# A change to a kernel

A Trainium2 kernel in raw Bass. Each change is traced through the code before it is run; then its result is given, and at the end why.

## The inputs

The reference program's inputs, by name, type and shape:

~~~text
L0_attn_x: float32 [2, 512, 512]
L0_attn_w_q: float32 [512, 512]
L0_attn_w_k: float32 [512, 512]
L0_attn_w_v: float32 [512, 512]
L0_attn_w_o: float32 [512, 512]
L0_ffn_gate_w: float32 [1376, 512]
L0_ffn_up_w: float32 [1376, 512]
L0_ffn_down_w: float32 [512, 1376]
L0_ffn_gate_scale: float32 []
L0_ffn_up_scale: float32 []
L0_ffn_down_scale: float32 []
L1_attn_in_proj_w: float32 [18560, 512]
L1_attn_conv_w: float32 [10240, 1, 4]
L1_attn_conv_b: float32 [10240]
L1_attn_dt_bias: float32 [128]
L1_attn_A_log: float32 [128]
L1_attn_D: float32 [128]
L1_attn_norm_w: float32 [8192]
L1_attn_out_w: float32 [512, 8192]
L1_ffn_lora_A: float32 [8, 16, 512]
L1_ffn_lora_B: float32 [8, 512, 16]
L1_ffn_W: float32 [512, 512]
L1_ffn_bias: float32 [512]
L1_ffn_lora_weights: float32 [8]
~~~

## The kernel

This version passes the check below. Parts that the changes do not touch are left out, as marked.

~~~python
from contextlib import ExitStack
import concourse.bass as bass
import numpy as np
from concourse import mybir
F32 = mybir.dt.float32
F32R = mybir.dt.float32r
ALU = mybir.AluOpType
ACT = mybir.ActivationFunctionType
AX = mybir.AxisListType
P = 128
B, L, D = 2, 512, 512
T = B * L
KT = D // P
NH, DK = 32, 16
HQ = 4
NQUAD = NH // HQ * B
NPRE = KT + 1
NB = 4
KSTACK = 48
NIT = NQUAD // NB
HALF = 64
PAIRED = (0, 2, 1, 3)
FF = 1376
FT = -(-FF // P)
PER = 3
H, HP, N, G = 128, 64, 128, 8
INTER = H * HP
CONV = INTER + 2 * G * N
CS = 128
# ... lines 30 to 32 left out
CU = HU * HP // P
# ... lines 34 to 36 left out
ENTRIES = ["B", "C", "g0", "x0", "x1", "g1", "g2", "x2", "x3", "g3", "products", "turn B",
# ... lines 38 to 54 left out
def after(eng, sem, value):
    if not isinstance(value, int) or value > 0:
        eng.wait_ge(sem, value)
class Feed:
    def __init__(self, nc, ctx, name, slots, raw_slots, used, side="left", home=None):
        self.slots, self.raw_slots, self.used = slots, raw_slots, used
        self.begun = 0
        self.raw = home
        if home is None:
            self.raw = ctx.enter_context(nc.sbuf_tensor(f"{name}_raw", [P, raw_slots, 512], F32, side=side))
        self.hi = ctx.enter_context(nc.sbuf_tensor(f"{name}_hi", [P, slots, 512], F32R, side=side))
        self.lo = ctx.enter_context(nc.sbuf_tensor(f"{name}_lo", [P, slots, 512], F32R, side=side))
        self.arrived = [ctx.enter_context(nc.semaphore(f"{name}_arrived{s}")) for s in range(raw_slots)]
        self.hi_done = ctx.enter_context(nc.semaphore(f"{name}_hi_done"))
        self.lo_done = ctx.enter_context(nc.semaphore(f"{name}_lo_done"))
# ... lines 70 to 93 left out
    def split_lo(self, dve, base, n, scale=None):
        dve.wait_ge(self.hi_done, base + (n + 1))
        hi = self.hi[:, n % self.slots, :].bitcast(F32)
        src = self.raw[:, n % self.raw_slots, :]
        lo = self.lo[:, n % self.slots, :]
# ... lines 99 to 103 left out
def product(pe, out, whi, wlo, xhi, xlo, start, stop):
    pe.matmul(out, wlo, xhi, start=start, stop=False)
    pe.matmul(out, whi, xlo, start=False, stop=False)
    return pe.matmul(out, whi, xhi, start=False, stop=stop)
# ... lines 108 to 130 left out
def emit_first_norm(nc, c, x_load, x, xhi, xlo, feed, ps):
    with ExitStack() as ctx:
        sem = lambda n: ctx.enter_context(nc.semaphore(f"ln0_{n}"))
        stats_done, var_done, std_done, rstd_done, normed, turned, hi_done, lo_done = map(
            sem, "stats_done var_done std_done rstd_done normed turned hi_done lo_done".split())
        x_in = [sem(f"x_in{t}") for t in range(NTOK)]
        sb = lambda n, s: ctx.enter_context(nc.sbuf_tensor(f"ln0_{n}", s, F32))
# ... lines 138 to 142 left out
        tokens = lambda t: slice(t * CS, (t + 1) * CS)
        @block.sync
        def _(sp):
            for t in range(NTOK):
                sp.dma_start(x[:, t, :], x_load[tokens(t), :]).then_inc(x_in[t], 16)
            feed.begin_load(sp)
        @block.tensor
        def _(pe):
            for t in range(NTOK):
                pe.wait_ge(normed, t + 1)
                after(pe, lo_done, t - slots + 1)
                for k in range(KT):
                    mm = pe.transpose(ps[:, t % slots, k, :], x[:, t, k * P:(k + 1) * P], c.ident[:])
                mm.then_inc(turned, 1)
        @block.scalar
        def _(act):
            for t in range(NTOK + 2):
# ... lines 160 to 163 left out
                if t >= 2:
                    act.wait_ge(turned, t - 1)
                    act.activation(xhi[:, :, tokens(t - 2)], ps[:, (t - 2) % slots, :, :], ACT.Copy
                                   ).then_inc(hi_done, 1)
            feed.begin_hi(act)
        @block.vector
        def _(dve):
            def moments(t):
                dve.wait_ge(x_in[t], 16)
# ... lines 173 to 175 left out
            def normalise(t):
# ... lines 177 to 179 left out
                dve.tensor_scalar(x[:, t, :], x[:, t, :], mv[:, t, 0:1], rs[:, t:t + 1], ALU.subtract, ALU.mult
                                  ).then_inc(normed, 1)
            def low(t):
                dve.wait_ge(hi_done, t + 1)
                dve.tensor_tensor(xlo[:, :, tokens(t)], ps[:, t % slots, :, :],
                                  xhi[:, :, tokens(t)].bitcast(F32), ALU.subtract).then_inc(lo_done, 1)
            for t in range(NTOK + 2):
                if t < NTOK:
                    moments(t)
                if 1 <= t <= NTOK:
                    normalise(t - 1)
                if t >= 2:
                    low(t - 2)
# ... lines 193 to 207 stand in the diff
        self.nm = sb("nm", [P, 2, HQ * 4])
    def clear(self, pool):
        pool.memset(self.ks[:].bitcast(F32), 1.0).then_inc(self.cleared, 1)
        pool.memset(self.vs[:], 1.0).then_inc(self.cleared, 1)
    def stack(self, sp, c, it, i):
        n = it * NB + i
        after(sp, self.key_sum, (n - NB + 1) * 16)
        r = it * P + i // 2 * 64
        for row, dst, side, part in ((0, self.qs, 0, 0), (1, self.qs, 0, 0), (2, self.qs, 0, 1),
                                     (0, self.ks, 1, 0), (1, self.ks, 1, 1), (2, self.ks, 1, 0)):
            for half in range(2):
                src = c.qk_rows[part, side, bass.ds(r + half * 2 * DK, 2 * DK), i % 2 * L:(i % 2 + 1) * L]
                at = half * HALF + row * DK
                sp.dma_start(dst[at:at + DK, i, :, :].bitcast(F32),
                             src.rearrange("(h d) t -> d h t", h=2)).then_inc(self.stacked[i], 16)
    def row_step(self, pe, rows, it, i, u, deep):
# ... lines 224 to 228 left out
        for half in range(2):
            at = slice(half * HALF, half * HALF + KSTACK)
            mm = pe.matmul(rows[:, u % deep, half, :], self.qs[at, i, u // 4, qt * P:(qt + 1) * P],
                           self.ks[at, i, u // 4, :], start=True, stop=True)
        mm.then_inc(self.row_sum, 1)
# ... lines 234 to 247 left out
def emit_qkv(nc, c, w, xhi, xlo, st, feed, tile_done):
    with ExitStack() as ctx:
        sem = lambda n: ctx.enter_context(nc.semaphore(f"qkv_{n}"))
        qk_h, qk_l, v_sum, v_out = map(sem, "qk_h qk_l v_sum v_out".split())
        NR = 3
        parts_out = [sem(f"parts_out{i}") for i in range(NR)]
        qk_hi = ctx.enter_context(nc.sbuf_tensor("qk_hi", [P, NR, T], F32R))
        qk_lo = ctx.enter_context(nc.sbuf_tensor("qk_lo", [P, NR, T], F32R))
        ps = ctx.enter_context(nc.psum_tensor("qkv_ps", [P, 3, B, L], F32))
        pv = ctx.enter_context(nc.psum_tensor("qkv_pv", [P, 2, 512], F32))
# ... lines 258 to 260 left out
        v, S = st.v, feed.slots
        @block.gpsimd
        def _(pool):
            st.clear(pool)
        @block.sync
        def _(sp):
            def parts(n):
                sp.wait_ge(qk_l, n + 1)
                for part, src in enumerate((qk_hi, qk_lo)):
                    sp.dma_start(c.qk_dram[part, n % 2 * KT + n // 2], src[:, n % NR, :].bitcast(F32)
                                 ).then_inc(parts_out[n % NR], 16)
                if n == 1:
                    for s in parts_out[0:2]:
                        sp.wait_ge(s, 32)
                    sp.wait_ge(st.cleared, 2)
                    for i in range(NB - 1):
                        st.stack(sp, c, 0, i)
# ... lines 278 to 287 left out
        def _(pe):
            for n in range(nqk):
                s = n % S
                pe.wait_ge(feed.lo_done, n + 1)
                if n >= 3:
                    pe.wait_ge(qk_l, n - 2)
                for b in range(B):
                    for k in range(KT):
                        mm = product(pe, ps[:, n % 3, b, :], feed.hi[:, s, k * P:(k + 1) * P],
                                     feed.lo[:, s, k * P:(k + 1) * P], xhi[:, k, b * L:(b + 1) * L],
                                     xlo[:, k, b * L:(b + 1) * L], k == 0, k == KT - 1)
                mm.then_inc(tile_done, 1)
            for t in range(NTOK):
                if t >= 2:
                    pe.wait_ge(v_out, t - 1)
                for k in range(KT):
                    if t == 0:
                        pe.wait_ge(feed.lo_done, nqk + k + 1)
                    s = (nqk + k) % S
                    mm = product(pe, pv[:, t % 2, :], xhi[:, k, t * P:(t + 1) * P],
                                 xlo[:, k, t * P:(t + 1) * P], feed.hi[:, s, :], feed.lo[:, s, :],
                                 k == 0, k == KT - 1)
                mm.then_inc(v_sum, 1)
                if t == 0:
                    pe.wait_ge(qk_l, nqk)
                for u in (2 * t, 2 * t + 1):
                    st.row_step(pe, ps, 0, u // 8, u % 8, 2)
        @block.scalar
        def _(act):
            def hi(n):
                act.wait_ge(tile_done, n + 1)
                after(act, parts_out[n % NR], n // NR * 32)
                act.activation(qk_hi[:, n % NR, :], ps[:, n % 3, :, :].rearrange("p b t -> p (b t)"),
                               ACT.Copy, scale=scale[n]).then_inc(qk_h, 1)
            for n in range(3 * KT):
                if n >= feed.begun:
                    feed.split_hi(act, 0, n, n // feed.raw_slots)
                if n >= S:
                    hi(n - S)
            for t in range(NTOK):
                act.wait_ge(v_sum, t + 1)
                act.activation(v[:, t, :], pv[:, t % 2, :], ACT.Copy).then_inc(v_out, 1)
        @block.vector
        def _(dve):
            def lo(n):
                dve.wait_ge(qk_h, n + 1)
                dve.scalar_tensor_tensor(qk_lo[:, n % NR, :], ps[:, n % 3, :, :].rearrange("p b t -> p (b t)"),
                                         scale[n], qk_hi[:, n % NR, :].bitcast(F32),
                                         ALU.mult, ALU.subtract).then_inc(qk_l, 1)
            for n in range(3 * KT):
                if n >= feed.begun:
                    feed.split_lo(dve, 0, n)
                if n >= S:
                    lo(n - S)
            for i in range(2):
# ... lines 343 to 354 stand in the diff
        max_in = [sem(f"max_in{i}") for i in range(NB)]
        sb = lambda n, s, d=F32: ctx.enter_context(nc.sbuf_tensor(f"att_{n}", s, d))
        nmh = sb("nmh", [HQ * 4, 2, P], F32R)
        nml = sb("nml", [HQ * 4, 2, P], F32R)
        pt = sb("pt", [P, 2, HQ, L])
        oe = sb("oe", [P, 2, L])
        scales = sb("scales", [P, 3])
        rows = ctx.enter_context(nc.psum_tensor("att_rows", [P, 1, 2, L], F32))
        keys = ctx.enter_context(nc.psum_tensor("att_keys", [P, 2, L], F32))
        pvs = ctx.enter_context(nc.psum_tensor("att_pv", [P, L], F32))
        ptr = ctx.enter_context(nc.psum_tensor("att_tr", [P, 512], F32))
        gu = ctx.enter_context(nc.psum_tensor("att_gu", [P, B, L], F32))
        block = ctx.enter_context(nc.Block())
        STEPS = NB * 8
# ... lines 369 to 379 stand in the diff
            body(0, False)
            with eng.Fori(1, NIT - 1) as it:
                body(it, False)
            body(NIT - 1, True)
        def step(it, i, d):
            return it + (i + d) // NB, (i + d) % NB
        @block.gpsimd
        def _(pool):
            def stage(it, i):
                n = it * NB + i
                after(pool, pv_step, (n - 1) * NC)
                src = v[:, i % 2 * NC:(i % 2 + 1) * NC, bass.ds(it * P + i // 2 * 64, 64)]
                pool.tensor_copy(vs[:, i % 2, :, :, 0:DK],
                                 src.rearrange("p t (h d) -> p t h d", h=HQ)).then_inc(v_staged, 1)
            def body(it, last):
# ... lines 395 to 401 stand in the diff
            sweep(pool, body)
        @block.sync
        def _(sp):
            def neg_max(it, i):
                n = it * NB + i
                sp.wait_ge(neg_lo, n + 1)
                for r, src in ((0, nmh), (1, nml)):
                    for half in range(2):
                        at = half * HALF + KSTACK + r
                        sp.dma_start(qs[at:at + 1, i, :, :].bitcast(F32)
                                     .rearrange("o j (q t) -> o (j q) t", q=4),
                                     src[half * 8:half * 8 + 8, i % 2, :].bitcast(F32)).then_inc(max_in[i], 16)
            def out(it, i):
                n = it * NB + i
                r = it * P + i // 2 * 64
                sp.wait_ge(out_copied, n + 1)
                for j in range(HQ):
                    for k in (1, 0):
# ... lines 420 to 428 stand in the diff
                for i in range(NB):
                    neg_max(it, i)
                    if not (last and i >= 1):
# ... lines 432 to 447 stand in the diff
                n = it * NB + i
                pe.wait_ge(neg_done, n + 1)
                after(pe, neg_lo, n)
                pe.transpose(ptr[0:HQ * 4, 0:P], nm[:, i % 2, :], c.ident[:]).then_inc(neg_t, 1)
            def key_step(it, i, u):
# ... lines 453 to 456 left out
                kt, j = u // HQ, PAIRED[u % HQ]
                at = slice(j // 2 * HALF, j // 2 * HALF + KSTACK + 2)
                pe.matmul(keys[:, u % 2, :], ks[at, i, j % 2, kt * P:(kt + 1) * P],
                          qs[at, i, j % 2, :], start=True, stop=True).then_inc(key_sum, 1)
            def pv(it, i, kt):
                n = it * NB + i
                pe.wait_ge(exp_done, n * 16 + (kt + 1) * HQ)
# ... lines 464 to 466 left out
                for j in range(HQ):
                    mm = pe.matmul(pvs[32 * j:32 * j + 32, :], vs[:, i % 2, kt, j, :],
                                   pt[:, kt % 2, j, :], start=(kt == 0), stop=(kt == NC - 1))
                mm.then_inc(pv_step, 1)
            def gate_up(it, m):
                nn, b, k, p = m // MM, m % MM // (MM // 2), m % (MM // 2) // 3, m % 3
                n = tile(it, nn)
                if k == 0 and p == 0:
                    if b == 0:
                        pe.wait_ge(feed.lo_done, n + 1)
                    after(pe, evac_done, n * 2 + (b - 1))
                whi, wlo = (part[:, nn % feed.slots, k * P:(k + 1) * P] for part in (feed.hi, feed.lo))
                ahi, alo = (part[:, k, b * L:(b + 1) * L] for part in (xhi, xlo))
                mm = pe.matmul(gu[:, b, :], wlo if p == 0 else whi, alo if p == 1 else ahi,
                               start=(k == 0 and p == 0), stop=(k == KT - 1 and p == 2))
                if k == KT - 1 and p == 2:
                    mm.then_inc(half_done if b == 0 else tile_done, 1)
            turn(0, 0)
            def body(it, last):
                for i in range(NB):
# ... lines 487 to 492 stand in the diff
                            turn(*step(it, i, 1))
                        if k == 0 and i > 0:
                            pv(it, i - 1, NC - 1)
                        elif k == 0 and (not isinstance(it, int) or it > 0):
# ... lines 497 to 503 stand in the diff
        @block.vector
        def _(dve):
            def low(it, i):
                n = it * NB + i
                dve.wait_ge(neg_hi, n + 1)
                if not isinstance(it, int) or it > 0 or i >= 2:
                    dve.wait_ge(max_in[(i + 2) % NB], (it + (0 if i < 2 else 1)) * 4 * 16)
                dve.tensor_tensor(nml[:, i % 2, :], ptr[0:HQ * 4, 0:P], nmh[:, i % 2, :].bitcast(F32),
                                  ALU.subtract).then_inc(neg_lo, 1)
            def out(it, i):
                n = it * NB + i
                dve.wait_ge(pv_step, n * NC + NC)
                if i >= 2:
                    dve.wait_ge(out_moved[i % 2], (it * 2 + 1) * 8 * 16)
                elif not isinstance(it, int) or it > 0:
                    dve.wait_ge(out_moved[i % 2], it * 2 * 8 * 16)
                dve.tensor_copy(oe[:, i % 2, :], pvs[:]).then_inc(out_copied, 1)
            def inner(it, nn, b):
                n = tile(it, nn)
                dst = h[:, bass.ds(it * PER + nn // 2, 1), b * L:(b + 1) * L].rearrange("p j t -> p (j t)")
                if nn % 2 == 0:
                    dve.wait_ge(tanh_done, it * (2 * PER) + (nn + b + 1))
                    dve.scalar_tensor_tensor(dst, dst, 1.0, gu[:, b, :], ALU.add, ALU.mult).then_inc(evac_done, 1)
                else:
                    dve.wait_ge(half_done if b == 0 else tile_done, n + 1)
# ... lines 529 to 531 left out
            def body(it, last):
                for i in range(NB):
                    for k in range(8):
                        kk = i * 8 + k
                        if not (last and i >= NB - 2):
                            st.maximum(dve, rows, *step(it, i, 2), k, 1)
                        if k == 1 and i > 0:
                            out(it, i - 1)
                        elif k == 1 and (not isinstance(it, int) or it > 0):
                            out(it - 1, NB - 1)
                        if k == 3 and not (last and i == NB - 1):
# ... lines 543 to 551 stand in the diff
            dve.tensor_tensor(scales[:, 2:3], sc(1), sc(2), ALU.mult).then_inc(scale_set, 1)
            dve.wait_ge(scale_set, 2)
            dve.tensor_tensor(scales[:, 1:2], scales[:, 0:1], scales[:, 2:3], ALU.mult).then_inc(scale_set, 1)
            low(0, 0)
            dve.wait_ge(scale_set, 3)
            sweep(dve, body)
            out(NIT - 1, NB - 1)
        @block.scalar
        def _(act):
            def high(it, i):
                n = it * NB + i
                act.wait_ge(neg_t, n + 1)
                if not isinstance(it, int) or it > 0 or i >= 2:
                    act.wait_ge(max_in[(i + 2) % NB], (it + (0 if i < 2 else 1)) * 4 * 16)
                act.activation(nmh[:, i % 2, :], ptr[0:HQ * 4, 0:P], ACT.Copy).then_inc(neg_hi, 1)
            def exps(it, i, u):
                n = it * NB + i
                kt = u // HQ
                act.wait_ge(key_sum, n * 16 + (u + 1))
                after(act, pv_step, n * NC + (kt - 1))
                act.activation(pt[:, kt % 2, PAIRED[u % HQ], :], keys[:, u % 2, :], ACT.Exp).then_inc(exp_done, 1)
            def gate(it, nn, b):
                n = tile(it, nn)
# ... lines 575 to 582 stand in the diff
                        feed.split_hi(act, it * (2 * PER), nn + 2, it * (2 * PER // feed.raw_slots) + (nn + 2) // feed.raw_slots)
            high(0, 0)
            feed.begin_hi(act)
            act.wait_ge(scale_set, 3)
            def body(it, last):
                for i in range(NB):
                    for u in range(16):
# ... lines 590 to 612 stand in the diff
        mv = sb("mean_var", [P, NTOK, 2])
        rs = sb("rstd", [P, NTOK])
        x1 = h[:, 0:4, :].rearrange("p j t -> p (j t)").rearrange("p (n d) -> p n d", n=NTOK)
        parts = lambda k: ratio if k % 2 == 0 else h[:, 0:2, :]
        xn = h[:, 4, :].rearrange("p (s d) -> p s d", s=2)
        xt = h[:, 5, :].rearrange("p (s k t) -> p s k t", s=2, k=KT)
        ps = ctx.enter_context(nc.psum_tensor("down_ps", [P, NTOK, D], F32))
        block = ctx.enter_context(nc.Block())
        FIRST = 2 * FT
        OUT = FIRST + FT
        tokens = lambda t: slice(t * CS, (t + 1) * CS)
        turned_tile = lambda t: ps[:, t, :].rearrange("p (k n) -> p k n", k=KT)
        @block.sync
        def _(sp):
            def attention(k):
                if k == 1:
                    sp.wait_ge(h_lo_done, 2)
                after(sp, a_lo_done, k - 1)
                for part in range(2):
                    sp.dma_start(parts(k)[:, part, :], c.att_dram[part, k * P:(k + 1) * P, :]
                                 ).then_inc(att_in[k % 2], 16)
            for s in att_moved:
                sp.wait_ge(s, NQUAD // 2 * 2 * HQ * 16)
            attention(0)
            for n in range(FIRST + 5, OUT + KT):
                feed.load(sp, w, W_FFN + n, 0, n)
                if n in (FIRST + 5, FIRST + 7, FIRST + 9):
                    attention((n - FIRST - 3) // 2)
                if n == FIRST + 11:
                    sp.wait_ge(h_lo_done, 7)
                    dt_feed.begin_load(sp)
                    ssm_feed.begin_load(sp)
            sp.wait_ge(a_lo_done, KT)
            sp.wait_ge(h_lo_done, 4)
            sp.dma_start(x1, c.x_rows.rearrange("(n p) d -> p n d", p=P)).then_inc(x_in, 16)
            for t in range(NTOK):
                sp.wait_ge(x_copied, t + 1)
                sp.dma_start(c.x1_dram[:, :, tokens(t)], xt[:, t % 2, :, :]).then_inc(x_out[t % 2], 16)
# ... lines 651 to 653 left out
        def _(pe):
            for k in range(FT):
                n = FIRST + k
                pe.wait_ge(feed.lo_done, n + 1)
                pe.wait_ge(h_lo_done, k + 1)
                q = n % feed.slots
                for t in range(NTOK):
                    mm = product(pe, ps[:, t, :], h_hi[:, k % 2, tokens(t)], h_lo[:, k % 2, tokens(t)],
                                 feed.hi[:, q, :], feed.lo[:, q, :], k == 0, False)
                mm.then_inc(tile_done, 1)
            def turn_norm(t):
                pe.wait_ge(scaled, t + 1)
                for k in range(KT):
                    mm = pe.transpose(turned_tile(t)[:, k, :], xn[:, t % 2, k * P:(k + 1) * P], c.ident[:])
                mm.then_inc(turned, 1)
            def turn_sum(t):
                pe.wait_ge(lo_done, t + 1)
                for k in range(KT):
                    mm = pe.transpose(turned_tile(t)[:, k, :], x1[:, t, k * P:(k + 1) * P], c.ident[:])
                mm.then_inc(x_turned, 1)
            for t in range(NTOK):
                for k in range(KT):
# ... lines 676 to 682 stand in the diff
                    turn_norm(t - 1)
                if t >= 2:
                    turn_sum(t - 2)
            turn_sum(NTOK - 2)
            turn_norm(NTOK - 1)
            turn_sum(NTOK - 1)
# ... lines 689 to 712 stand in the diff
            dt_feed.begin_hi(act)
            ssm_feed.begin_hi(act)
            for t in range(NTOK + 2):
                if 1 <= t <= NTOK:
                    act.wait_ge(turned, t)
                    act.activation(xhi[:, :, tokens(t - 1)], turned_tile(t - 1), ACT.Copy).then_inc(hi_done, 1)
                if t < NTOK:
                    act.wait_ge(var_done, t + 1)
                    act.activation(rs[:, t:t + 1], mv[:, t, 1:2], ACT.Sqrt, bias=c.eps[:, 0:1]
                                   ).then_inc(std_done, 1)
                if t >= 2:
                    act.wait_ge(x_turned, t - 1)
                    after(act, x_out[t % 2], (t - 2) // 2 * 16)
# ... lines 726 to 735 stand in the diff
                part = parts(k)[:, 1, half * 512:(half + 1) * 512]
                dve.reciprocal(part, part).then_inc(recip, 1)
            def divide(k):
                dve.wait_ge(recip, k * 2 + 2)
                num, den = (parts(k)[:, part, :] for part in range(2))
# ... lines 741 to 752 stand in the diff
                    invert(k // 2 - 1, 1)
                    divide(k // 2 - 1)
                if k in (3, 5, 7, 9):
                    a_low(k // 2 - 1)
            def add(t):
                if t == 0:
                    dve.wait_ge(x_in, 16)
                dve.wait_ge(summed, t + 1)
                dve.tensor_tensor(x1[:, t, :], x1[:, t, :], ps[:, t, :], ALU.add).then_inc(added, 1)
                dve.wait_ge(added, t + 1)
# ... lines 763 to 765 left out
            def scale(t):
# ... lines 767 to 770 left out
                dve.tensor_scalar(xn[:, t % 2, :], x1[:, t, :], mv[:, t, 0:1], rs[:, t:t + 1],
                                  ALU.subtract, ALU.mult).then_inc(scaled, 1)
            def low(t):
                dve.wait_ge(hi_done, t + 1)
                dve.tensor_tensor(xlo[:, :, tokens(t)], turned_tile(t), xhi[:, :, tokens(t)].bitcast(F32),
                                  ALU.subtract).then_inc(lo_done, 1)
            for t in range(NTOK):
                add(t)
                if t >= 1:
                    low(t - 1)
                scale(t)
            low(NTOK - 1)
        @block.gpsimd
        def _(pool):
            for n in range(FIRST + 2, OUT):
                feed.split_lo(pool, 0, n)
            for k in range(KT):
                n = OUT + k
                pool.wait_ge(o_hi_done, k + 1)
                pool.tensor_tensor(o_lo[:, k, :], feed.raw[:, n % feed.raw_slots, :], o_hi[:, k, :].bitcast(F32),
                                   ALU.subtract).then_inc(feed.lo_done, 1)
            dt_feed.begin_lo(pool)
            ssm_feed.begin_lo(pool)
def emit_ssm(nc, c, w, xhi, xlo, feed, tile_done, dt_feed, dt_tile):
    with ExitStack() as ctx:
        sem = lambda n: ctx.enter_context(nc.semaphore(f"ssm_{n}"))
        (tap_done, taps, conv_done, x_done, gate_done, turned, xp_done, xw_done,
         seg_done, exp_done, cecl_done, st_done, y_done, states_done, decayed,
         state_done, t2_done, g_done, sq_done, sqa_done, sqs_done, cb_sum, cb_done,
         bt_turned, bt_done, c_copied, var_sum, var_done, var_out) = map(
            sem, (
# ... lines 802 to 805 left out
        dt_act, dt_dve, dt_turned, dt_copied, cum_out, par_out = map(
            sem, "dt_act dt_dve dt_turned dt_copied cum_out par_out".split())
        pre_done, pre_out = sem("pre_done"), sem("pre_out")
        rms_in, rms_sum, rms_std, rms_inv, rms_out = map(sem, "rms_in rms_sum rms_std rms_inv rms_out".split())
# ... lines 810 to 813 left out
        sb = lambda n, s: ctx.enter_context(nc.sbuf_tensor(f"ssm_{n}", s, F32))
# ... lines 815 to 841 left out
        pp = ctx.enter_context(nc.psum_tensor("ssm_pp", [P, 2, B, L], F32))
        p_y = ctx.enter_context(nc.psum_tensor("ssm_py", [P, 2, CU, CS], F32))
        p_state = ctx.enter_context(nc.psum_tensor("ssm_pstate", [P, CU * P], F32))
        p_turn = ctx.enter_context(nc.psum_tensor("ssm_turn", [P, CU * P], F32))
# ... lines 846 to 852 left out
        FIRST = ENTRIES.index("turn B") + 1
        DT_SUM, DT_EXP, DT_TURN = 1, 3, 5
        AHEAD = 2
        AT = [(12,), (13,), (14, 15), (16,), (17,), (18,), (19,), (20,), (21,), (22, 23), (24,),
# ... lines 857 to 1007 left out
        def _(pe):
# ... lines 1009 to 1021 left out
            def entry(g, e):
                g, e = place(g, e)
                slot_free(g, e)
                if is_tile(e):
# ... lines 1026 to 1028 left out
                    for b in range(B):
                        for k in range(KT):
                            mm = product(pe, pp[:, e % 2, b, :], feed.hi[:, q, k * P:(k + 1) * P],
# ... lines 1032 to 1036 left out
                if ENTRIES[e] == "products":
                    pe.wait_ge(x_done, g * NCV + 2)
                    for t in range(NTOK):
                        mm = pe.matmul(dst[:, t, :], bc[:, 0, t * CS:(t + 1) * CS],
                                       bc[:, 1, t * CS:(t + 1) * CS], start=True, stop=True)
                    mm.then_inc(cb_sum, 1)
                else:
                    for t in range(NTOK):
                        mm = pe.transpose(dst[:, t, :], bc[:, 0, t * CS:(t + 1) * CS], c.ident[:])
                    mm.then_inc(bt_turned, 1)
            def turn(g, s):
# ... lines 1048 to 1053 left out
                for ct in range(CU):
                    mm = pe.transpose(p_turn[:, ct * P:(ct + 1) * P],
                                      xc[:, s // NTOK, ct, t * CS:(t + 1) * CS], c.ident[:])
                mm.then_inc(turned, 1)
            def squares(b, unit):
                mm = pe.matmul(p_state[0:32, :], c.ones[:, 0:32], sqs[:, unit, b * L:(b + 1) * L],
                               start=True, stop=True)
                mm.then_inc(var_sum, 1)
            def scan(g, s):
                t, ch = s % NTOK, s % NC
                unit = 1 if s < NTOK else 0
                summed = s >= NTOK or before(g, 0, 1) is not None
# ... lines 1066 to 1084 left out
                for ct in range(CU):
# ... lines 1086 to 1091 left out
                    for r in range(2):
                        h = 2 * ct + r
                        mm = pe.matmul(p_y[r * HP:(r + 1) * HP, s % 2, ct, :], xp[:, s % 2, h * HP:(h + 1) * HP],
# ... lines 1095 to 1097 left out
            for b in range(B):
                for k in range(KT):
                    mm = product(pe, pp[:, 1, b, :], dt_feed.hi[:, 0, k * P:(k + 1) * P],
# ... lines 1101 to 1103 left out
            for e in range(FIRST):
# ... lines 1105 to 1107 left out
                if e == DT_TURN:
                    pe.wait_ge(dt_dve, 5 + NTOK)
                    pe.wait_ge(dt_act, 4 + NTOK)
                    for i in range(6):
# ... lines 1112 to 1114 left out
                        for q in range(NC):
                            t = i % 2 * NC + q
                            mm = pe.transpose(dt_bank(i)[:, q, :], src[:, t * CS:(t + 1) * CS], c.ident[:])
# ... lines 1118 to 1137 left out
        def _(act):
            def high(r):
                gg, rr = r
                feed.split_hi(act, gg * GT, rr, gg * (GT // feed.raw_slots) + rr // feed.raw_slots)
# ... lines 1142 to 1220 left out
            def body(g, last):
                for s in range(NS):
# ... lines 1223 to 1238 left out
                    tiles = [r for r in (real(g, e, AHEAD) for e in AT[s] if is_tile(e)) if exists(r, last)]
# ... lines 1240 to 1388 left out
        def _(pool):
# ... lines 1390 to 1429 left out
            def low(r):
                gg, rr = r
                feed.split_lo(pool, gg * GT, rr)
# ... lines 1433 to 1452 left out
def emit_out(nc, c, w, xhi, xlo, x_out):
    with ExitStack() as ctx:
        sem = lambda n: ctx.enter_context(nc.semaphore(f"out_{n}"))
# ... lines 1456 to 1460 left out
        NR, NQ, NB = 4, 2, 2 * CU
        g_in = [sem(f"g_in{i}") for i in range(NR)]
        feed = Feed(nc, ctx, "out", 4, 4, tile_done)
        sb = lambda n, s, d=F32: ctx.enter_context(nc.sbuf_tensor(f"out_{n}", s, d))
# ... lines 1465 to 1469 left out
        h_hi, h_lo = sb("h_hi", [P, T], F32R), sb("h_lo", [P, T], F32R)
# ... lines 1471 to 1475 left out
        ps = ctx.enter_context(nc.psum_tensor("out_ps", [P, KT, T], F32))
# ... lines 1477 to 1492 left out
        def _(sp):
# ... lines 1494 to 1508 left out
            def body(g, last):
                first = isinstance(g, int) and not last
# ... lines 1511 to 1531 left out
        def _(pe):
            def spread(base, n, hi, lo, start, stop):
                pe.wait_ge(feed.lo_done, base + (n + 1))
                q = n % feed.slots
                for b in range(B):
                    for o in range(KT):
                        mm = product(pe, ps[:, o, b * L:(b + 1) * L], feed.hi[:, q, o * P:(o + 1) * P],
# ... lines 1539 to 1550 left out
        def _(act):
            def norm_w(g, j):
                return c.vec[:, bass.ds(g * NB + (V_NW + j), 1)]
            def high(g, n):
                feed.split_hi(act, g * NB, n, g * (NB // feed.raw_slots) + n // feed.raw_slots,
                              norm_w(g, n - PRE) if n >= PRE else lc[:, 0:1] if n == PRE - 1 else None)
# ... lines 1557 to 1576 left out
        def _(dve):
            def low(g, n):
                scale = (c.vec[:, bass.ds(g * NB + (V_NW + n - PRE), 1)] if n >= PRE else
                         lc[:, 0:1] if n == PRE - 1 else None)
                feed.split_lo(dve, g * NB, n, scale)
# ... lines 1582 to 1603 left out
            def body(g, last):
                for j in range(NB):
                    if j == 2 and isinstance(g, int) and not last:
                        dve.wait_ge(std, 1)
                        dve.reciprocal(sums[:], sums[:]).then_inc(rstd, 1)
                    if j == NB - 2 and isinstance(g, int) and not last:
                        dve.wait_ge(rest_in, (G - 1) * 16)
                    if last and j >= NB - KT:
                        k = j - (NB - KT)
                        if k == 0:
                            dve.wait_ge(x_in, 16)
# ... lines 1615 to 1619 left out
                    low(g, PRE + j)
            passes(dve, body)
            dve.wait_ge(tile_done, PRE + G * NB)
            dve.wait_ge(base_added, KT)
            for o in range(KT):
                dve.scalar_tensor_tensor(x[:, o, :], ps[:, o, :], c.vec[:, V_OB + o:V_OB + o + 1], x[:, o, :],
                                         ALU.add, ALU.add).then_inc(added, 1)
class Constants:
    pass
def build(nc, w, vec, x_rows, x_out, upto=99):
# ... lines 1630 to 1643 left out
    with ExitStack() as ctx:
        sb = lambda cx, n, s, d=F32, side="left": cx.enter_context(nc.sbuf_tensor(n, s, d, side=side))
# ... lines 1646 to 1649 left out
        xhi, xlo = sb(ctx, "xhi", [P, KT, T], F32R), sb(ctx, "xlo", [P, KT, T], F32R)
        sem = lambda cx, n: cx.enter_context(nc.semaphore(n))
        with ExitStack() as cs:
            ssm_done, dt_done = sem(cs, "ssm_tile_done"), sem(cs, "dt_tile_done")
            ssm_feed = Feed(nc, cs, "ssm", 3, 3, ssm_done)
            dt_feed = Feed(nc, cs, "dtw", 1, 1, dt_done, home=())
            with ExitStack() as cx:
                ffn_done = sem(cx, "ffn_tile_done")
# ... lines 1658 to 1665 stand in the diff
                        qkv_feed.begin(3, w, W_QKV)
                        with ExitStack() as ca:
                            ps = ca.enter_context(nc.psum_tensor("ln0_ps", [P, 4, KT, CS], F32))
# ... lines 1669 to 1680 stand in the diff
        emit_out(nc, c, w, xhi, xlo, x_out)
def layout(i):
    a = {k: np.ascontiguousarray(v) for k, v in i.items()}
    def cols(m):
        m = m.reshape(-1, P, KT, P)
# ... lines 1686 to 1688 left out
    def padded(m):
        return np.concatenate([m, np.zeros((FT * P - FF, m.shape[1]), m.dtype)])
# ... lines 1691 to 1695 left out
    parts = {"B": (zb, 1), "C": (zc, 1), "x": (zx, 2 * CU), "g": (zg, 2 * CU)}
    groups = []
    for g in range(G):
        for e in ENTRIES:
            if e[0] in parts:
                tiles, per_group = parts[e[0]]
                groups.append(tiles[g * per_group + int(e[1:] or 0)])
# ... lines 1703 to 1719 left out
def kernel(**inputs):
# ... lines 1721 to 1729 left out
    return np.ascontiguousarray(r.results[0]["out"].T).reshape(B, L, D)
~~~

## The check

Each version is built for the chip and then run in the instruction-level simulator with its race detector on. The run must end, and the outputs must be finite and agree with the reference within bounds. A version can fail by a data race, a semaphore race, a deadlock, NaN or inf, wrong values, a read of memory that it has not written, or a refusal by the build. The simulator fills memory that was never written with NaN and refuses most reads of bytes that still belong to an earlier tile. The race detector takes semaphore waits and drains, with what follows from them, as order. Queue order serves between TensorE's matmuls and transposes, except in the row-tile case below; on another engine it does not order a compute instruction's write after an earlier compute instruction's read, whatever the distance. It also counts as data races, when nothing orders them, two engines on one PSUM bank and 32-partition quadrant, reads included; two matmuls from different row tiles of one tiling mode into one bank and quadrant; and two Pool instructions in which different Q7 cores both read or both write the same 16 partitions, the cores being counted from each operand's start partition. A wait on an engine's compute instruction covers its earlier compute instructions. Most reads of SBUF or PSUM bytes last written under another tensor's name are refused, padding included.

## Change 1, to the kernel above

~~~diff
--- before.py
+++ after.py
@@ -193,15 +193,27 @@
             feed.begin_lo(dve)
 def over_partitions(rows):
     return rows.rearrange("g t -> (g t)").rearrange("(p k) -> p k", p=P)
+class Hidden:
+    def __init__(self, nc, ctx, h, qs, ks):
+        sem = lambda n: ctx.enter_context(nc.semaphore(f"hid_{n}"))
+        self.hi_done, self.lo_done = sem("hi_done"), sem("lo_done")
+        self.h = h
+        part = lambda x: x[:].rearrange("p n j t -> p n (j t)")
+        self.hi, self.lo = part(qs), part(ks)
+    def high(self, act, k):
+        act.activation(self.hi[:, k % 2, :], self.h[:, k, :], ACT.Copy).then_inc(self.hi_done, 1)
+    def low(self, dve, k):
+        dve.wait_ge(self.hi_done, k + 1)
+        dve.tensor_tensor(self.lo[:, k % 2, :], self.h[:, k, :], self.hi[:, k % 2, :].bitcast(F32), ALU.subtract
+                          ).then_inc(self.lo_done, 1)
 class Stacks:
-    def __init__(self, nc, ctx):
+    def __init__(self, nc, ctx, qs, ks):
         sem = lambda n: ctx.enter_context(nc.semaphore(f"stk_{n}"))
         sb = lambda n, s, d=F32: ctx.enter_context(nc.sbuf_tensor(f"stk_{n}", s, d))
         self.cleared, self.key_sum = sem("cleared"), sem("key_sum")
         self.row_sum, self.max_done, self.neg_done, self.neg_t = map(sem, "row_sum max_done neg_done neg_t".split())
         self.stacked = [sem(f"stacked{i}") for i in range(NB)]
-        self.qs = sb("qs", [P, NB, HQ // 2, L], F32R)
-        self.ks = sb("ks", [P, NB, HQ // 2, L], F32R)
+        self.qs, self.ks = qs, ks
         self.vs = sb("vs", [P, 2, NC, HQ, 32])
         self.v = sb("v", [P, NTOK, D])
         self.mx = sb("mx", [P, 2, HQ * 4])
@@ -343,12 +355,13 @@
                 for u in range(8):
                     st.maximum(dve, ps, 0, i, u, 2)
                 st.negate(dve, 0, i)
-def emit_attention(nc, c, w, xhi, xlo, st, h, feed, tile_done, out_moved):
+def emit_attention(nc, c, w, xhi, xlo, st, hid, feed, tile_done, out_moved):
     with ExitStack() as ctx:
         sem = lambda n: ctx.enter_context(nc.semaphore(f"att_{n}"))
         neg_hi, neg_lo = sem("neg_hi"), sem("neg_lo")
         exp_done, pv_step, out_copied, v_staged = map(
             sem, "exp_done pv_step out_copied v_staged".split())
+        h = hid.h
         half_done, tanh_done, evac_done, scale_set = map(sem, "half_done tanh_done evac_done scale_set".split())
         key_sum, stacked, qs, ks, vs, v = st.key_sum, st.stacked, st.qs, st.ks, st.vs, st.v
         neg_done, neg_t, nm = st.neg_done, st.neg_t, st.nm
@@ -369,11 +382,16 @@
         MM = 3 * KT * B
         def tiles(last):
             return 2 * (FT - PER * (NIT - 1)) if last else 2 * PER
-        def products(kk, last):
-            per = tiles(last) * MM
+        def products(kk, it):
+            per = tiles(is_last(it)) * MM
+            if isinstance(it, int) and it == 0:
+                first = lambda j: MM + j * (per - MM) // STEPS if j else 0
+                return range(first(kk), first(kk + 1))
             return range(kk * per // STEPS, (kk + 1) * per // STEPS)
-        def ended(kk, last):
-            return [(m // MM, m % MM // (MM // 2)) for m in products(kk, last) if m % (MM // 2) == MM // 2 - 1]
+        def is_last(it):
+            return isinstance(it, int) and it == NIT - 1
+        def ended(kk, it):
+            return [(m // MM, m % MM // (MM // 2)) for m in products(kk, it) if m % (MM // 2) == MM // 2 - 1]
         def tile(it, nn):
             return it * (2 * PER) + nn
         def sweep(eng, body):
@@ -395,7 +413,7 @@
                 for i in range(NB):
                     stage(it, i)
                     for k in range(8):
-                        for nn, half in ended(i * 8 + k, last):
+                        for nn, half in ended(i * 8 + k, it):
                             if half == 0:
                                 feed.split_lo(pool, it * (2 * PER), nn + 2)
             feed.begin_lo(pool)
@@ -420,9 +438,9 @@
                         sp.dma_start(c.att_dram[k, bass.ds(r + j * DK, DK), i % 2 * L:(i % 2 + 1) * L],
                                      oe[32 * j + DK * k:32 * j + DK * (k + 1), i % 2, :]
                                      ).then_inc(out_moved[i % 2], 16)
-            def weights(it, i, last):
+            def weights(it, i):
                 for k in range(8):
-                    for nn, half in ended(i * 8 + k, last):
+                    for nn, half in ended(i * 8 + k, it):
                         if half == 0:
                             feed.load(sp, w, W_FFN + tile(it, nn + 5), it * (2 * PER), nn + 5)
             def body(it, last):
@@ -432,16 +450,16 @@
                         st.stack(sp, c, *step(it, i, 3))
                     if i > 0:
                         out(it, i - 1)
-                        weights(it, i - 1, last)
+                        weights(it, i - 1)
                     elif not isinstance(it, int) or it > 0:
                         out(it - 1, NB - 1)
-                        weights(it - 1, NB - 1, False)
+                        weights(it - 1, NB - 1)
             feed.begin_load(sp)
             for n in range(feed.begun, 5):
                 feed.load(sp, w, W_FFN + n, 0, n)
             sweep(sp, body)
             out(NIT - 1, NB - 1)
-            weights(NIT - 1, NB - 1, True)
+            weights(NIT - 1, NB - 1)
         @block.tensor
         def _(pe):
             def turn(it, i):
@@ -487,6 +505,9 @@
                     for k in range(8):
                         if not (last and i >= NB - 2):
                             st.row_step(pe, rows, *step(it, i, 2), k, 1)
+                        early = products(0, it)[:MM] if isinstance(it, int) and it == 0 and i == 0 and k == 0 else ()
+                        for m in early:
+                            gate_up(it, m)
                         key_step(it, i, 2 * k)
                         key_step(it, i, 2 * k + 1)
                         if k == 1 and not (last and i == NB - 1):
@@ -497,7 +518,7 @@
                             pv(it - 1, NB - 1, NC - 1)
                         if k in (2, 4, 6):
                             pv(it, i, k // 2 - 1)
-                        for m in products(i * 8 + k, last):
+                        for m in products(i * 8 + k, it)[len(early):]:
                             gate_up(it, m)
             sweep(pe, body)
             pv(NIT - 1, NB - 1, NC - 1)
@@ -543,9 +564,11 @@
                             low(*step(it, i, 1))
                         if k == 7 and not (last and i >= NB - 2):
                             st.negate(dve, *step(it, i, 2))
-                        for nn, b in ended(kk - 1, last) if kk else ():
+                        for nn, b in ended(kk - 1, it) if kk else ():
                             inner(it, nn, b)
-                for nn, b in ended(STEPS - 1, last):
+                        if last and i == NB - 1 and k in (4, 5):
+                            hid.low(dve, k - 4)
+                for nn, b in ended(STEPS - 1, it):
                     inner(it, nn, b)
             sc = lambda k: c.vec[:, V_SC + k:V_SC + k + 1]
             dve.tensor_scalar(scales[:, 0:1], sc(0), 0.5, None, ALU.mult).then_inc(scale_set, 1)
@@ -575,8 +598,8 @@
                 act.wait_ge(half_done if b == 0 else tile_done, n + 1)
                 dst = h[:, bass.ds(it * PER + nn // 2, 1), b * L:(b + 1) * L].rearrange("p j t -> p (j t)")
                 act.activation(dst, gu[:, b, :], ACT.Tanh, scale=scales[:, 0:1]).then_inc(tanh_done, 1)
-            def events(it, kk, last):
-                for nn, b in ended(kk, last):
+            def events(it, kk):
+                for nn, b in ended(kk, it):
                     if nn % 2 == 0:
                         gate(it, nn, b)
                     if b == 0:
@@ -590,23 +613,28 @@
                         exps(it, i, u)
                         kk = i * 8 + u // 2 - 1
                         if u % 2 == 0 and kk >= 0:
-                            events(it, kk, last)
+                            events(it, kk)
+                        if last and i == NB - 1 and u in (6, 8):
+                            act.wait_ge(key_sum, NQUAD * 16 - 2 * 16)
+                            hid.high(act, u // 2 - 3)
                         if u == 4 and not (last and i == NB - 1):
                             high(*step(it, i, 1))
-                events(it, STEPS - 1, last)
+                events(it, STEPS - 1)
             sweep(act, body)
-def emit_down(nc, c, w, xhi, xlo, h, feed, tile_done, att_moved, dt_feed, ssm_feed):
+def emit_down(nc, c, w, xhi, xlo, hid, feed, tile_done, att_moved, dt_feed, ssm_feed):
     with ExitStack() as ctx:
         sem = lambda n: ctx.enter_context(nc.semaphore(f"down_{n}"))
-        (h_hi_done, h_lo_done, recip, normed, a_hi_done, a_lo_done, o_hi_done, x_in, summed, added,
+        h, h_hi_done, h_lo_done = hid.h, hid.hi_done, hid.lo_done
+        (recip, normed, a_hi_done, a_lo_done, o_hi_done, x_in, summed, added,
          stats_done, var_done, std_done, rstd_done, scaled, turned, hi_done, lo_done, x_turned, x_copied) = map(
-            sem, ("h_hi_done h_lo_done recip normed a_hi_done a_lo_done o_hi_done x_in summed added "
+            sem, ("recip normed a_hi_done a_lo_done o_hi_done x_in summed added "
                   "stats_done var_done std_done rstd_done scaled turned hi_done lo_done x_turned x_copied").split())
         att_in = [sem(f"att_in{k}") for k in range(2)]
         x_out = [sem(f"x_out{k}") for k in range(2)]
         sb = lambda n, s, d=F32: ctx.enter_context(nc.sbuf_tensor(f"down_{n}", s, d))
-        h_hi, h_lo = sb("h_hi", [P, 2, T], F32R), sb("h_lo", [P, 2, T], F32R)
-        a_hi, a_lo = sb("a_hi", [P, KT, T], F32R), sb("a_lo", [P, KT, T], F32R)
+        h_hi, h_lo = hid.hi, hid.lo
+        a_hi, a_lo = sb("a_hi", [P, 2, T], F32R), sb("a_lo", [P, 2, T], F32R)
+        weighted = lambda k: (a_hi[:, k, :], a_lo[:, k, :]) if k < 2 else (h_hi[:, k, :], h_lo[:, k, :])
         o_hi, o_lo = sb("o_hi", [P, KT, D], F32R), sb("o_lo", [P, KT, D], F32R)
         ratio = sb("ratio", [P, 2, T])
         stats = sb("stats", [P, NTOK, 6])
@@ -676,7 +704,8 @@
                     if t == 0:
                         pe.wait_ge(a_lo_done, k + 1)
                         pe.wait_ge(feed.lo_done, OUT + k + 1)
-                    mm = product(pe, ps[:, t, :], a_hi[:, k, tokens(t)], a_lo[:, k, tokens(t)],
+                    whi, wlo = weighted(k)
+                    mm = product(pe, ps[:, t, :], whi[:, tokens(t)], wlo[:, tokens(t)],
                                  o_hi[:, k, :], o_lo[:, k, :], False, k == KT - 1)
                 mm.then_inc(summed, 1)
                 if t >= 1:
@@ -689,24 +718,23 @@
         @block.scalar
         def _(act):
             def h_high(k):
-                after(act, tile_done, FIRST + k - 1 if k >= 2 else 0)
-                act.activation(h_hi[:, k % 2, :], h[:, k, :], ACT.Copy).then_inc(h_hi_done, 1)
+                act.wait_ge(tile_done, FIRST + k - 1)
+                hid.high(act, k)
             def a_high(k):
                 act.wait_ge(normed, k + 1)
-                act.activation(a_hi[:, k, :], parts(k)[:, 0, :], ACT.Copy).then_inc(a_hi_done, 1)
+                act.activation(weighted(k)[0], parts(k)[:, 0, :], ACT.Copy).then_inc(a_hi_done, 1)
             def o_high(k):
                 n = OUT + k
                 act.wait_ge(feed.arrived[n % feed.raw_slots], (n // feed.raw_slots + 1) * 16)
                 act.activation(o_hi[:, k, :], feed.raw[:, n % feed.raw_slots, :], ACT.Copy).then_inc(o_hi_done, 1)
-            h_high(0)
             for k in range(FT):
-                if k + 1 < FT:
+                if 0 < k < FT - 1:
                     h_high(k + 1)
                 if k + 2 < FT:
                     feed.split_hi(act, 0, FIRST + k + 2, (FIRST + k + 2) // feed.raw_slots)
                 elif k + 2 < FT + KT:
                     o_high(k + 2 - FT)
-                if k in (2, 4, 6, 8):
+                if k in (3, 5, 7, 9):
                     a_high(k // 2 - 1)
             for k in range(2, KT):
                 o_high(k)
@@ -726,10 +754,6 @@
                     act.activation(xt[:, t % 2, :, :], turned_tile(t - 2), ACT.Copy).then_inc(x_copied, 1)
         @block.vector
         def _(dve):
-            def h_low(k):
-                dve.wait_ge(h_hi_done, k + 1)
-                dve.tensor_tensor(h_lo[:, k % 2, :], h[:, k, :], h_hi[:, k % 2, :].bitcast(F32), ALU.subtract
-                                  ).then_inc(h_lo_done, 1)
             def invert(k, half):
                 if half == 0:
                     dve.wait_ge(att_in[k % 2], (k // 2 + 1) * 32)
@@ -741,12 +765,12 @@
                 dve.tensor_tensor(num, num, den, ALU.mult).then_inc(normed, 1)
             def a_low(k):
                 dve.wait_ge(a_hi_done, k + 1)
-                dve.tensor_tensor(a_lo[:, k, :], parts(k)[:, 0, :], a_hi[:, k, :].bitcast(F32), ALU.subtract
+                whi, wlo = weighted(k)
+                dve.tensor_tensor(wlo, parts(k)[:, 0, :], whi.bitcast(F32), ALU.subtract
                                   ).then_inc(a_lo_done, 1)
-            h_low(0)
             for k in range(FT):
-                if k + 1 < FT:
-                    h_low(k + 1)
+                if 0 < k < FT - 1:
+                    hid.low(dve, k + 1)
                 if k in (1, 3, 5, 7):
                     invert(k // 2, 0)
                 if k in (2, 4, 6, 8):
@@ -1658,8 +1682,10 @@
                 ffn_feed = Feed(nc, cx, "ffn", 3, 3, ffn_done)
                 ffn_feed.begin(2, w, W_FFN)
                 att_moved = [sem(cx, f"att_moved{i}") for i in range(2)]
+                qs = sb(cx, "stk_qs", [P, NB, HQ // 2, L], F32R)
+                ks = sb(cx, "stk_ks", [P, NB, HQ // 2, L], F32R)
                 with ExitStack() as cy:
-                    st = Stacks(nc, cy)
+                    st = Stacks(nc, cy, qs, ks)
                     with ExitStack() as cz:
                         qkv_done = sem(cz, "qkv_tile_done")
                         qkv_feed = Feed(nc, cz, "qkv", 4, 4, qkv_done)
@@ -1669,12 +1695,13 @@
                             emit_first_norm(nc, c, x_rows, st.v, xhi, xlo, qkv_feed, ps)
                         emit_qkv(nc, c, w, xhi, xlo, st, qkv_feed, qkv_done)
                     h = sb(cx, "ffn_h", [P, FT, T], F32, "right")
-                    emit_attention(nc, c, w, xhi, xlo, st, h, ffn_feed, ffn_done, att_moved)
+                    hid = Hidden(nc, cx, h, qs, ks)
+                    emit_attention(nc, c, w, xhi, xlo, st, hid, ffn_feed, ffn_done, att_moved)
                 if upto <= 1: return
                 dt_feed.raw = h[:, 6:7, 0:512]
                 ssm_feed.begin(3, w, W_SSM)
                 dt_feed.begin(1, w, W_DT)
-                emit_down(nc, c, w, xhi, xlo, h, ffn_feed, ffn_done, att_moved, dt_feed, ssm_feed)
+                emit_down(nc, c, w, xhi, xlo, hid, ffn_feed, ffn_done, att_moved, dt_feed, ssm_feed)
             if upto <= 3: return
             emit_ssm(nc, c, w, xhi, xlo, ssm_feed, ssm_done, dt_feed, dt_done)
         if upto <= 4: return
~~~

### Trace

Step 1. Hunks in order.
- New class `Hidden`: semaphores `hid_hi_done` and `hid_lo_done`; views of `qs` and `ks` as [128, 4, 1024]; `high` on ACT, `low` on DVE.
- `Stacks`: takes `qs` and `ks` instead of allocating them.
- `emit_attention` head: takes `hid`, sets `h = hid.h`.
- `products`/`ended`: take `it`; a new schedule for `it == 0`; new `is_last`.
- Pool, SP `weights`: follow the new `ended`.
- PE body: `early` gate/up matmuls (PSUM `gu`) placed before `key_step`.
- DVE body: `ended(kk - 1, it)`, and `hid.low` in the last pass.
- ACT body: `events(it, kk)`, and `hid.high` at u = 6 and 8 of the last pass.
- `emit_down`: `h_hi`/`h_lo` become the views of `qs`/`ks`; `a_hi`/`a_lo` shrink to two slots, with k = 2, 3 in view slots 2, 3; `a_high` moves to k = 3, 5, 7, 9; `h_low` is removed; `h_high` starts at 2.
- `build`: `qs`, `ks` and `hid` live in `cx`.

Step 2. Views and space. `qs` is [128, 4, 2, 512], so `p n (j t)` gives rows of 1024 = T, matching `h[:, k, :]`. It is F32R, written by ACT Copy and read by DVE through `bitcast(F32)`, as the old `h_hi` was. In `emit_down`, `qs` and `ks` add 32 KiB per partition; `h_hi`/`h_lo` remove 16 KiB and the halved `a_hi`/`a_lo` remove 16 KiB. The net is zero. In attention the two buffers only change owner.

Step 3. Does `hid.high` overwrite `qs` slots that are still read? It waits for `key_sum` at `NQUAD * 16 - 2 * 16` = 224, which is all key steps of n = 0..13. Slots 0 and 1 are last read at n = 12 and 13, and their row steps are earlier on PE. The last `stack` in the final pass is at i = 0, for slot 3. `h[:, 0:2]` was written by DVE in pass 0; PE has since waited on `evac_done` far beyond that before reaching 224, so the ACT read is ordered. `hid.low` waits for `hi_done`, which carries the same order to `ks`. These accesses are ordered.

Step 4. Can the last pass stall at `hid.low(0)`, DVE k = 4 (kk = 28)? It needs ACT u = 6, which needs `key_sum` 247 from PE k = 3. DVE has already done `inner` through `ended(27)`, so PE is not held there. `hid.low(1)` at k = 5 needs ACT u = 8, after `events(27)`, whose evacuations DVE issued earlier. There is no cycle in this place.

Step 5. The schedule of pass 0, with numbers. MM = 3·4·2 = 24, per = 6·24 = 144, STEPS = 32. `first = lambda j: MM + j * (per - MM) // STEPS if j else 0` parses as a conditional over the whole sum. So first(0) = 0, first(1) = 24 + 120//32 = 27, first(2) = 31, first(3) = 35, first(32) = 144. The ranges cover 0..143 without gap. products(0, 0) = 0..26, products(1, 0) = 27..30. A middle trip, kk = 15, is 80..83.

`early` = 0..23, all of tile 0, both halves. The remainder at kk = 0, `products(i * 8 + k, it)[len(early):]`, is 24, 25, 26.

Step 6. Does the register-`it` call `weights(it - 1, NB - 1)` agree with pass 0's schedule? For i = 3 the general schedule ends half 0 of nn = 5 (m = 131) at kk = 29; pass 0 ends it at kk = 28. The half-0 end of nn = 4 (m = 107) is at kk 23 and 22, both in i = 2. Both give only nn = 5, so the loads match.

Step 7. The first trip on PE, it = 0, i = 0, k = 0. The order is `row_step(0, 2, 0)`; gate_up 0..23; `key_step` 0 and 1; then gate_up 24.

m = 0: b = 0, `feed.lo_done` ≥ 1, evac value 0·2 − 1, which `after` skips. m = 11 increments `half_done`. m = 12: b = 1, evac value 0, skipped. m = 23 increments `tile_done`.

m = 24: nn = 1, b = 0, k = 24 % 12 // 3 = 0, p = 0. It executes `pe.wait_ge(feed.lo_done, n + 1)`, value 2, and `after(pe, evac_done, n * 2 + (b - 1))`, value 1. PE holds here until `evac_done` reaches 1.

Step 8. Who raises `evac_done` to 1? It is `inner(0, 0, 0)` on DVE. Since nn is even it runs `dve.wait_ge(tanh_done, it * (2 * PER) + (nn + b + 1))`, value 1, before the instruction with `then_inc(evac_done, 1)`.

Who raises `tanh_done` to 1? It is `gate(0, 0, 0)` on ACT, called from `events(0, 0)`, because ended(0, 0) = [(0, 0), (0, 1)]. In the ACT body, `kk = i * 8 + u // 2 - 1` and the call runs for even u with kk ≥ 0, so kk = 0 comes at u = 2. The line before it is `exps(it, i, u)`, which at u = 2 runs `act.wait_ge(key_sum, n * 16 + (u + 1))`, value 3.

Who raises `key_sum` to 3? It is `key_step(0, 0, 2)`, issued by PE at k = 1, after m = 24 in PE's program. PE has issued only key steps 0 and 1, so `key_sum` stops at 2.

Step 9. Does anything break that ring? `key_sum` is incremented on the printed lines only by `key_step`; QKV's `row_step` increments `row_sum`. No printed line before the sweep increments `tanh_done` or `evac_done`; the prologue runs `turn`, `low(0, 0)`, `high(0, 0)` and scale setup. The wait on m = 24 stands in PE's own stream, and the Trainium skill's PSUM page has matmuls starting in program order, with only weight loads pulled ahead, so `key_step` 2 cannot pass it. The ring is PE (`evac_done` 1) → DVE (`tanh_done` 1) → ACT (`key_sum` 3) → PE k = 1. DVE is also placed badly: `inner` for ended(0) comes at kk = 1, after `st.maximum` of u = 1, whose row step is also at PE k = 1; its wait is left out and not needed here.

In the old schedule, m = 11 fell in kk = 2 and m = 24 in kk = 5, leaving whole key steps between them for ACT to reach its gate. The new one puts both in kk = 0.

Step 10. The rest, briefly. In `emit_down`, h_high(2) waits for `tile_done` 23, when the k = 0 products have read slot 0. a_high(0) at ACT k = 3 needs DVE's divide at k = 2, which needs only h_high(3) from ACT k = 2. SP's `attention(2)` at FIRST + 7 waits for `a_lo_done` 1, which needs loads no later than FIRST + 5. View slots 2 and 3 are written after PE's first down tiles, hence after key steps n = 14, 15. No fault shows there.

Step 11. Weighing. No race or bad read was found ahead of the stall, and the stall does not depend on timing: three in-order streams wait on each other in the first trip of pass 0. The forecast is a deadlock, at PE's m = 24 waiting for `evac_done` 1.

Verdict before the run: it deadlocks (chance of passing: 3 in 100).

### Result

The version deadlocked.

~~~text
DeadlockException: Deadlock detected!
simulate(): machine quiescent with 45 timeline(s) still parked — deadlock:
  core 0 I-1039: parked on SemWait { wait: SyncWait { sync_type: semaphore, id: 164, ant_name: Some("att_neg_lo"), wait_mode: sem_ge_imm, wait_value: Some(2), wait_reg: None }, receive_overhead_ns: 0 }
  core 0 I-1766: parked on SemWait { wait: SyncWait { sync_type: semaphore, id: 171, ant_name: Some("att_evac_done"), wait_mode: sem_ge_imm, wait_value: Some(1), wait_reg: None }, receive_overhead_ns: 29 }
  core 0 I-3396: parked on SemWait { wait: SyncWait { sync_type: semaphore, id: 123, ant_name: Some("stk_row_sum"), wait_mode: sem_ge_imm, wait_value: Some(18), wait_reg: None }, receive_overhead_ns: 7 }
[cut]
~~~

## Trying a fix

Step 8 found it: `att_evac_done` 1 is PE's wait at m = 24; `stk_row_sum` 18 and `att_neg_lo` 2 match DVE and SP held behind it. The list is cut. `first(1)` must be 24, putting m = 24 after k = 1's key steps.

~~~diff
--- before.py
+++ after.py
@@ -386,5 +386,5 @@
             per = tiles(is_last(it)) * MM
             if isinstance(it, int) and it == 0:
-                first = lambda j: MM + j * (per - MM) // STEPS if j else 0
+                first = lambda j: MM + (j - 1) * (per - MM) // (STEPS - 1) if j else 0
                 return range(first(kk), first(kk + 1))
             return range(kk * per // STEPS, (kk + 1) * per // STEPS)
~~~

Step 0 keeps only m = 0..23, all early; m = 24 follows `key_step` 2, so ACT can gate and DVE can evacuate. The remaining 120 products spread over 31 steps, ending at 144. Half 0 of nn = 4 and 5 still ends at kk 22 and 28, so `weights` agrees across passes. Buffer reuse lies 13 products apart, over three steps. Left-out waits and `emit_down`, which the stall hid, remain the risk. Chance of passing: 84 in 100.

The patched version passed the check.

The run confirms that the stall is gone and that nothing in `emit_down`, which it hid, fails the check; the version was not run on a chip. The patch cures the fault, and adds no wait. All of `early` stays; given up is only that products 24..26 run at kk = 0; the 120 products from 24 on are spaced anew. The try's "over three steps" does not hold for the first reuse of `gu[:, 0, :]`: m = 11 is in step 0 and m = 24 in step 1, so only key steps 0 to 3, step 1's row step and its `turn` are sure to stand between the two steps' products. Matching `stk_row_sum` 18 to DVE guesses at a left-out wait.

## Why change 1 failed

The deciding rule comes from the code and the Trainium skill's PSUM page: matmuls start in program order, so a wait in front of one holds every later key step and row step of PE. What protected these lines before was distance: the first reuse of `gu[:, 0, :]` came whole steps after the half that filled it, with row steps and key steps between for DVE and ACT. A chip would hang as well (not run).

The trace in hindsight. The forecast was right. Step 7 decided it: the remainder 24..26 at kk = 0 puts the `evac_done` 1 wait ahead of PE's k = 1 work. Step 9 holds as a chain of needs, but DVE likely stops earlier than its `tanh_done` wait: at `st.maximum` for u = 1, whose wait is left out and which step 9 set aside as "not needed here". That closes a second ring; the ACT ring alone would also suffice. The clearances of steps 3, 4 and 10 agree with the patched version, which keeps those lines and passes.

To carry over. When a change pulls work forward in one engine's in-order stream, find each wait in the moved or leftover range and check that every engine needed to satisfy it can get there without anything that stream issues later; recount the boundary at the first index.
